# A change to a kernel

A Trainium2 kernel in raw Bass. Each change is traced through the code before it is run; then its result is given, and at the end why.

## The inputs

The reference program's inputs, by name, type and shape:

~~~text
x: float32 [32, 64, 256]
ctx_512: float32 [32, 1601, 128]
L0_xattn_Wq: float32 [256, 256]
L0_xattn_bq: float32 [256]
L0_xattn_Wk: float32 [128, 256]
L0_xattn_bk: float32 [256]
L0_xattn_Wv: float32 [128, 256]
L0_xattn_bv: float32 [256]
L0_xattn_Wo: float32 [256, 256]
L0_xattn_bo: float32 [256]
L0_attn_w_qkv: float32 [256, 768]
L0_ffn_gate_w: float32 [8, 256]
L0_ffn_rms_w: float32 [256]
L0_ffn_W1: float32 [8, 704, 256]
L0_ffn_W2: float32 [8, 704, 256]
L0_ffn_W3: float32 [8, 256, 704]
L1_xattn_Wq: float32 [256, 256]
L1_xattn_Wkv: float32 [512, 128]
L1_xattn_Wo: float32 [256, 256]
L1_attn_W_in: float32 [1024, 256]
L1_attn_W_out: float32 [256, 512]
L1_attn_conv_w_fwd: float32 [512, 4]
L1_attn_conv_b_fwd: float32 [512]
L1_attn_Wx_fwd: float32 [96, 512]
L1_attn_Wdt_fwd: float32 [512, 64]
L1_attn_bdt_fwd: float32 [512]
L1_attn_A_log_fwd: float32 [512, 16]
L1_attn_D_fwd: float32 [512]
L1_attn_conv_w_rev: float32 [512, 4]
L1_attn_conv_b_rev: float32 [512]
L1_attn_Wx_rev: float32 [96, 512]
L1_attn_Wdt_rev: float32 [512, 64]
L1_attn_bdt_rev: float32 [512]
L1_attn_A_log_rev: float32 [512, 16]
L1_attn_D_rev: float32 [512]
L1_ffn_wi_w: float32 [1024, 256]
L1_ffn_wo_w: float32 [256, 1024]
L1_ffn_lora_As: float32 [8, 16, 256]
L1_ffn_lora_Bs: float32 [8, 1024, 16]
L1_ffn_top_k_indices: int32 [2]
L1_ffn_top_k_values: float32 [2]
~~~

## The kernel

This version passes the check below. Parts that the changes do not touch are left out, as marked.

~~~python
import concourse.bass as bass
from concourse import mybir
from concourse.alu_op_type import AluOpType as ALU
from contextlib import ExitStack
F32 = mybir.dt.float32
F32R = mybir.dt.float32r
U32 = mybir.dt.uint32
I32 = mybir.dt.int32
ACT = mybir.ActivationFunctionType
AX = mybir.AxisListType
ds = bass.ds
P = 128
B, LQ, D = 32, 64, 256
LKV, DC = 1601, 128
H, DH = 16, 16
TOK = B * LQ
# ... lines 17 to 20 left out
TPB = NB // P
# ... lines 22 to 25 left out
NE, DE = 8, 704
FLT_MAX = 3.4028234663852886e38
SLOT_BLOCKS = (2 * TOK + NE * (P - 1)) // P
M_CONST_PARTS = [("rows_before", P), ("ones", P), ("experts", NE), ("tile_chain", NE * NT), ("whole_blocks", NT),
                 ("blocks", SLOT_BLOCKS), ("within", P), ("tokens", NT)]
M_CONST = sum(n for _, n in M_CONST_PARTS)
EC = -(-DE // P)
ELAST = DE - (EC - 1) * P
DI, NS, KC, R = 512, 16, 4, 64
# ... lines 35 to 39 left out
    def sb(name, shape, dt=F32):
        return ctx.enter_context(nc.sbuf_tensor(name, shape, dt))
    def ps(name, shape, dt=F32):
        return ctx.enter_context(nc.psum_tensor(name, shape, dt))
    def sem(name):
        s = ctx.enter_context(nc.semaphore(name))
        sem.taken.append(s)
        return s
    sem.taken = []
# ... lines 49 to 61 left out
def layer_norm(nc, tag, x_sb, xnT, ident, rms=None, rows=None, loads=None):
    UT = 4
    with ExitStack() as ctx:
        sb, ps, sem = alloc(nc, ctx)
# ... lines 66 to 87 left out
        def tile(t):
            return x_sb[:, ds(t, 1), :].rearrange("p a d -> p (a d)")
        def add_norm(dve, t):
            dve.wait_ge(xn_done, t + 1)
            nc.vector.tensor_scalar(tile(t), tile(t), gain[:, ds(t, 1)], offset[:, ds(t, 1)], ALU.mult, ALU.add)
# ... lines 93 to 97 left out
        def _(dve):
# ... lines 99 to 107 left out
            with dve.Fori(0, NT // UT) as turn:
                for j in range(UT):
                    t = turn * UT + j
                    nc.vector.bn_stats(stats[:, ds(t, 1), :].rearrange("p a s -> p (a s)"), tile(t)
# ... lines 112 to 130 left out
            with dve.Fori(0, NT // UT) as turn:
                for j in range(UT):
# ... lines 133 to 136 left out
                    nc.vector.tensor_scalar(xn[:, j, :], tile(t), moments[:, ds(t, 1), 0:1].rearrange("p a s -> p (a s)"),
                                            by[:, ds(t, 1)], ALU.subtract, ALU.mult).then_inc(xn_done, 1)
# ... lines 139 to 143 left out
        def _(act):
# ... lines 145 to 150 left out
            with act.Fori(0, NT // UT) as turn:
                for j in range(UT):
                    t = turn * UT + j
                    if rms is not None:
                        act.wait_ge(xn_done, t + 1)
                        nc.scalar.activation(rows[:, ds(t, 1), :].rearrange("p a d -> p (a d)"), xn[:, j, :], ACT.Copy)
                    act.wait_ge(transposed, t + UT + 1)
                    if rms is not None:
                        for c in range(KD):
                            ins = nc.scalar.activation(xnT[:, c, ds(t * P, P)], xT[:, j, c * P:(c + 1) * P],
                                                       ACT.Copy, scale=rms[:, c:c + 1])
                    else:
                        ins = nc.scalar.activation(xnT[:, :, ds(t * P, P)],
                                                   xT[:, j, 0:KD * P].rearrange("p (c n) -> p c n", c=KD), ACT.Copy)
# ... lines 165 to 177 left out
def cross_attention(nc, tag, x_sb, ident, pair_mask, ctxT, wq, wk, wv, wo, bq, bv, bo, source=None, returned=None):
# ... lines 179 to 241 left out
    ORDER = PROLOGUE + [op for s in range(STEPS) for op in step_ops(s)] + [("P", STEPS - 1), ("W", B // 2 - 1)]
    AT = {op: n for n, op in enumerate(ORDER)}
    READS = {"act": 0, "dve": 0}
    READ = []
# ... lines 246 to 249 left out
    with ExitStack() as ctx:
        sb, ps, sem = alloc(nc, ctx)
# ... lines 252 to 288 left out
        w_in = sem(f"{tag}_w_in")
# ... lines 290 to 310 left out
        def loads(sp):
# ... lines 312 to 324 left out
            sp.dma_start(wo_sb[:, :, :], wo).then_inc(w_in, 16)
            if bo is not None:
                sp.dma_start(bv_sb[:, :], bv).then_inc(w_in, 16)
                sp.dma_start(bo_sb[:, :], bo.partition_broadcast(P)).then_inc(w_in, 16)
        SPLITS = [(w * NB, NB if w < WIDE - 1 else LKV - w * NB) for w in range(WIDE)]
        def split_context(pool, b, w):
# ... lines 331 to 335 left out
            nc.gpsimd.tensor_tensor(raw_lo[of], raw[of], raw_hi[of].bitcast(F32), ALU.subtract).then_inc(raw_lo_done, 1)
        def split_weights(pool, n):
# ... lines 338 to 341 left out
            nc.gpsimd.tensor_tensor(low[:, :], full[:, :], high[:, :].bitcast(F32), ALU.subtract).then_inc(w_lo_done, 1)
# ... lines 343 to 402 left out
        def _(pe):
# ... lines 404 to 407 left out
            def bias_row(op):
                dst = open_bank(op)
                pe.wait_ge(w_in, 16 * NW)
# ... lines 411 to 445 left out
            def project_keys(op):
# ... lines 447 to 450 left out
                for m, (c, k0, kn) in enumerate(SHARES[n]):
                    kn += kn % 2
                    for i, (w, part) in enumerate(((wk_hi, raw_hi), (wk_lo, raw_hi), (wk_hi, raw_lo))):
# ... lines 454 to 456 left out
            def largest(op):
# ... lines 458 to 463 left out
                for m, (c, k0, kn) in enumerate(SHARES[n]):
# ... lines 465 to 475 left out
            def project_values(op):
# ... lines 477 to 480 left out
                for h, i in enumerate(tiles(g)):
                    for m, (part, w) in enumerate(((raw_hi, wv_hi), (raw_hi, wv_lo), (raw_lo, wv_hi))):
# ... lines 483 to 485 left out
            def project_out(op):
                dst = open_bank(op)
                pe.wait_ge(w_in, 16 * NW)
# ... lines 489 to 493 left out
            def weigh(op):
# ... lines 495 to 502 left out
                for h, i in enumerate(mine):
# ... lines 504 to 606 left out
        def _(act):
            def keep_keys(op):
# ... lines 609 to 613 left out
                nc.scalar.activation(kT[:, b % 2, c:c + m, k0:k0 + kn],
                                     bank(op)[:, 0:m * even].rearrange("p (c k) -> p c k", c=m)[:, :, 0:kn], ACT.Copy
                                     ).then_inc(act_free, 1)
            def keep_values(op):
# ... lines 618 to 620 left out
                nc.scalar.activation(
                    v_sb[rows, g, 0:n, :, 0:4:3, :].rearrange("p a h s d -> p (a h) s d"),
                    bank(op)[rows, 0:n * D].rearrange("p (a s d) -> p a s d", s=2, d=DH), ACT.Copy).then_inc(act_free, 1)
# ... lines 624 to 627 left out
            def keep_rows(pair):
                act.wait_ge(transposed, pair + 1)
                nc.scalar.activation(xnT[:, :, pair * 2 * P:(pair + 1) * 2 * P],
                                     score_ps[:, pair % 2, :].rearrange("p (c n) -> p c n", c=KD), ACT.Copy
# ... lines 632 to 645 left out
            def keep_later(op):
                pair = op[1]
                made(act, op)
                nc.scalar.activation(xnT[:, :, pair * 2 * P:(pair + 1) * 2 * P],
                                     bank(op).rearrange("p (c n) -> p c n", c=KD), ACT.Copy).then_inc(act_free, 1)
# ... lines 651 to 665 left out
            nc.scalar.activation(bq_scaled[:, :], bq_sb[:, :], ACT.Copy, scale=DH ** -0.5).then_inc(bq_done, 1)
# ... lines 667 to 713 left out
        def _(pool):
# ... lines 715 to 739 left out
            def fetch(t, i, done):
                prob, slot, slot_out = returned
                nc.gpsimd.indirect_dma_start(back[:, t % BACK, i, :], None, slot_out,
                                             bass.IndirectOffsetOnAxis(ap=slot[:, i, t:t + 1], axis=0)).then_inc(done, 16)
            if returned is not None:
                for t in range(UT):
                    for i in range(2):
                        fetch(t, i, front_returned)
# ... lines 748 to 768 left out
            for s in range(STEPS):
# ... lines 770 to 780 left out
                if s in RETURNED_AT:
                    t = RETURNED_AT[s]
                    pool.wait_ge(second_added, t - BACK + 1)
                    fetch(t, s % 2, late_returned[t % BACK])
# ... lines 785 to 789 left out
        def _(dve):
# ... lines 791 to 852 left out
            def keep_bias(op):
                made(dve, op)
                dve.wait_ge(w_in, 16 * NW)
# ... lines 856 to 943 left out
def self_attention(nc, x_sb, ident, a):
# ... lines 945 to 948 left out
    with ExitStack() as ctx:
        sb, ps, sem = alloc(nc, ctx)
# ... lines 951 to 961 left out
        w_in = sem("s_w_in")
        def loads(sp):
            sp.dma_start(w_sb[:, :, :], a["s_w"]).then_inc(w_in, 16)
            sp.dma_start(mask[:, :], a["s_mask"]).then_inc(w_in, 16)
# ... lines 966 to 1048 left out
        def _(pe):
# ... lines 1050 to 1106 left out
            pe.wait_ge(w_in, 32)
# ... lines 1108 to 1121 left out
        def _(act):
            def keep(t):
# ... lines 1124 to 1126 left out
                for h in range(2):
                    nc.scalar.activation(qz[:, t % 2, :, h, :],
                                         qk_ps[:, 0:KD, :].rearrange("p c (s q) -> p (c s) q", q=LQ), ACT.Copy,
                                         scale=mask[:, h:h + 1])
                nc.scalar.activation(kT[:, t % 2, :, :], qk_ps[:, KD:2 * KD, :], ACT.Copy).then_inc(kept, 1)
            def keep_values(t):
# ... lines 1133 to 1135 left out
                for s in range(2):
                    ins = nc.scalar.activation(v_sb[rows_of(s), t % VB, :, s, :],
                                               value_ps[rows_of(s), 0:D].rearrange("p (a d) -> p a d", d=2 * DH), ACT.Copy)
                ins.then_inc(v_done, 1)
            def keep_turned(t, half):
# ... lines 1141 to 1143 left out
                nc.scalar.activation(pT[:, t % 2, half * HALF:(half + 1) * HALF, :], pT_ps[:, :, :], ACT.Copy
# ... lines 1145 to 1151 left out
            def keep_rows(t):
# ... lines 1153 to 1155 left out
                nc.scalar.activation(xnT[:, t % 2, :, :], normed_rows().rearrange("p (c n) -> p c n", c=KD), ACT.Copy
# ... lines 1157 to 1174 left out
            act.wait_ge(w_in, 32)
# ... lines 1176 to 1192 left out
        def _(dve):
            def shift(t):
# ... lines 1195 to 1200 left out
                nc.vector.tensor_tensor(
# ... lines 1202 to 1204 left out
                    ALU.subtract).then_inc(shift_done, 1)
            def divide(t):
# ... lines 1207 to 1217 left out
                for s in range(2):
                    for h in range(2):
                        own = rows_of(h)
                        to = o_sb[rows_of(s), t % 2, :, :].rearrange("p (c j h) d -> p h j c d", c=KD, h=2)[:, h]
                        weights = recip[own, :, s].rearrange("p (j c d) -> p j c d", c=KD, d=1)
                        ins = nc.vector.tensor_tensor(
                            to, pv_ps[own, :, s, h * DH:(h + 1) * DH].rearrange("p (j c) d -> p j c d", c=KD),
# ... lines 1225 to 1244 left out
def experts(nc, x_sb, ident, a, prob, slot, slot_out, rows_out, rows_in):
    with ExitStack() as ctx:
        sb, ps, sem = alloc(nc, ctx)
        w1 = sb("m_w1", [P, NE, KD, DE])
        w2 = sb("m_w2", [P, NE, KD, DE])
        w3 = sb("m_w3", [P, NE, EC, D])
        rms_w = sb("m_rms_w", [P, KD])
        block_expert = sb("m_block_expert", [P, SLOT_BLOCKS], I32)
        normed_rows = nc.dram_tensor("m_normed_rows", (TOK, D), F32, kind="Internal").ap()
        slot_token = sb("m_slot_token", [P, SLOT_BLOCKS], U32)
        block_rows = sb("m_block_rows", [P, 2, D])
        rms_in = sem("m_rms_in")
        w_in = sem("m_w_in")
        stored = [sem(f"m_stored{j}") for j in range(2)]
        sem.taken.extend([rows_out] + rows_in)
        with ExitStack() as inner:
            route(nc, inner, x_sb, ident, a, w1, w2, w3, rms_w, prob, slot, block_expert, normed_rows,
                  slot_token, block_rows, rms_in, w_in, rows_out, rows_in)
        expert_blocks(nc, ctx, sem, ident, w1, w2, w3, rms_w, block_expert, normed_rows, slot_token, block_rows, slot_out,
                      w_in, rows_in, stored)
# ... lines 1265 to 1267 left out
def route(nc, ctx, x_sb, ident, a, w1, w2, w3, rms_w, prob, slot, block_expert, normed_rows,
          slot_token, block_rows, rms_in, w_in, rows_out, rows_in):
    sb, ps, sem = alloc(nc, ctx)
# ... lines 1271 to 1305 left out
    both = sb("m_both", [P, NE, NT])
    upto = sb("m_upto", [P, NE, NT])
    before = sb("m_before", [P, NE, NT])
# ... lines 1309 to 1319 left out
    in_block = sb("m_in_block", [P, 2, NT, SLOT_BLOCKS])
    at_place = xnT[:, :, :].rearrange("p c n -> p (c n)").rearrange("p (i t n) -> p i t n", i=2, t=NT)
    ended = sb("m_ended", [P, SLOT_BLOCKS, NE])
    expert_f = sb("m_expert_f", [P, SLOT_BLOCKS])
# ... lines 1324 to 1348 left out
    def _(sp):
# ... lines 1350 to 1352 left out
        for e in range(NE):
            for dst, src in ((w1, a["m_w1"]), (w2, a["m_w2"]), (w3, a["m_w3"])):
                sp.dma_start(dst[:, e, :, :], src[e, :, :, :]).then_inc(w_in, 16)
    @block.tensor
    def _(pe):
# ... lines 1358 to 1391 left out
        for i in range(2):
            for t in range(NT):
                if t % PART == 0:
                    pe.wait_ge(placed, i * 2 + t // PART + 1)
                ins = nc.tensor.matmul(gate_ps[:, 0:SLOT_BLOCKS], at_place[:, i, t, :], in_block[:, i, t, :],
# ... lines 1397 to 1399 left out
    def _(act):
# ... lines 1401 to 1404 left out
        for k in range(KD):
            ins = nc.scalar.activation(gate_scaled[:, k, :], gate_w[:, k, :], ACT.Copy, scale=rms_w[:, k:k + 1])
# ... lines 1407 to 1411 left out
        for pair in range(PAIRS):
            act.wait_ge(transposed, pair + 1)
            nc.scalar.activation(xnT[:, :, pair * 2 * P:(pair + 1) * 2 * P],
                                 xT_ps[:, pair % 2, :].rearrange("p (c n) -> p c n", c=KD), ACT.Copy).then_inc(copied, 1)
# ... lines 1416 to 1421 left out
    def _(dve):
# ... lines 1423 to 1456 left out
        for t in range(NT):
            nc.vector.tensor_scalar(rows[:, t, :], x_sb[:, t, :], moments[:, t, 0:1], scale[:, t:t + 1],
                                    ALU.subtract, ALU.mult).then_inc(rows_done, 1)
        dve.wait_ge(rows_done, NT)
        for t in range(NT):
            nc.vector.tensor_scalar(x_sb[:, t, :], x_sb[:, t, :], gain[:, t:t + 1], offset[:, t:t + 1], ALU.mult, ALU.add)
        dve.wait_ge(c_in, 32)
        dve.wait_ge(logits_done, 1)
        link(nc.vector.tensor_copy(logits[:, :, :].rearrange("p t e -> p (t e)"), gate_ps[:, 0:NT * NE]))
        best(logits, 0, first)
        link(nc.vector.scalar_tensor_tensor(logits[:, :, :], first[:, :, :], -FLT_MAX, logits[:, :, :],
                                            ALU.mult, ALU.add))
        best(logits, 1, second)
        nc.vector.tensor_tensor(gap[:, :], top[:, 1, :], top[:, 0, :], ALU.subtract).then_inc(gap_done, 1)
        link(nc.vector.tensor_tensor(both[:, :, :].rearrange("p e t -> p t e"), first[:, :, :], second[:, :, :], ALU.add))
        link(nc.vector.tensor_tensor_scan(upto[:, :, :].rearrange("p e t -> p (e t)"), cols["tile_chain"],
                                          both[:, :, :].rearrange("p e t -> p (e t)"), 0.0, ALU.mult, ALU.add))
        nc.vector.tensor_tensor(before[:, :, :], upto[:, :, :], both[:, :, :], ALU.subtract).then_inc(before_done, 1)
        dve.wait_ge(e_done, 1)
        link(nc.vector.tensor_scalar(denom[:, :], expo[:, :], 1.0, None, ALU.add))
        link(nc.vector.reciprocal(prob[:, 0, :], denom[:, :]))
        link(nc.vector.tensor_tensor(prob[:, 1, :], expo[:, :], prob[:, 0, :], ALU.mult))
        dve.wait_ge(prefix_done, 1)
        link(nc.vector.tensor_copy(count[:, :], count_ps[:, 0:NE]))
        link(nc.vector.tensor_tensor(over[:, :, :], over_tiles(count[:, :]),
                                     cols["whole_blocks"].rearrange("p (e t) -> p e t", e=1).broadcast_to([P, NE, NT]),
                                     ALU.is_gt))
        link(nc.vector.tensor_reduce(blocks[:, :], over[:, :, :], AX.X, ALU.add))
        link(nc.vector.tensor_tensor_scan(block_end[:, :], cols["ones"][:, 0:NE], blocks[:, :], 0.0, ALU.mult, ALU.add))
        link(nc.vector.tensor_tensor(base[:, :], block_end[:, :], blocks[:, :], ALU.subtract))
        link(nc.vector.tensor_scalar(base[:, :], base[:, :], float(P), None, ALU.mult))
        link(nc.vector.tensor_tensor(place[:, :, :], prefix_ps[:, 0:NE * NT].rearrange("p (e t) -> p e t", e=NE),
                                     over_tiles(base[:, :]), ALU.add))
        for i, hot in enumerate((first, second)):
            link(nc.vector.tensor_tensor(mine[:, i, :, :], place[:, :, :], hot[:, :, :].rearrange("p t e -> p e t"),
                                         ALU.mult))
            link(nc.vector.tensor_reduce(slot_f[:, i, :], mine[:, i, :, :].rearrange("p e t -> p t e"), AX.X, ALU.add))
        link(nc.vector.tensor_scalar(slot_block[:, :, :], slot_f[:, :, :], 1.0 / P, -(P - 1.0) / (2 * P), ALU.mult, ALU.add))
        link(nc.vector.tensor_scalar(slot_block[:, :, :], slot_block[:, :, :], ROUND, None, ALU.add))
        link(nc.vector.tensor_scalar(slot_block[:, :, :], slot_block[:, :, :], -ROUND, None, ALU.add))
        link(nc.vector.scalar_tensor_tensor(slot_within[:, :, :], slot_block[:, :, :], -float(P), slot_f[:, :, :],
                                            ALU.mult, ALU.add))
        for i in range(2):
            link(nc.vector.tensor_tensor(
                in_block[:, i, :, :], slot_block[:, i, :].rearrange("p (t b) -> p t b", b=1).broadcast_to([P, NT, SLOT_BLOCKS]),
                cols["blocks"].rearrange("p (t b) -> p t b", t=1).broadcast_to([P, NT, SLOT_BLOCKS]), ALU.is_equal))
            nc.vector.tensor_tensor(
                in_block[:, i, :, :], in_block[:, i, :, :],
                cols["tokens"].rearrange("p (t b) -> p t b", b=1).broadcast_to([P, NT, SLOT_BLOCKS]), ALU.mult)
            for t in range(0, NT, PART):
                nc.vector.tensor_tensor(
                    at_place[:, i, t:t + PART, :],
                    slot_within[:, i, t:t + PART].rearrange("p (t n) -> p t n", n=1).broadcast_to([P, PART, P]),
                    cols["within"].rearrange("p (t n) -> p t n", t=1).broadcast_to([P, PART, P]), ALU.is_equal
                ).then_inc(placed, 1)
        nc.vector.tensor_copy(slot[:, :, :], slot_f[:, :, :])
        link(nc.vector.tensor_tensor(
            ended[:, :, :], block_end[:, :].rearrange("p (b e) -> p b e", b=1).broadcast_to([P, SLOT_BLOCKS, NE]),
            cols["blocks"].rearrange("p (b e) -> p b e", e=1).broadcast_to([P, SLOT_BLOCKS, NE]), ALU.is_le))
        dve.wait_ge(tokens_found, 1)
        nc.vector.tensor_copy(slot_token[:, :], gate_ps[:, 0:SLOT_BLOCKS]).then_inc(tokens_done, 1)
        link(nc.vector.tensor_reduce(expert_f[:, :], ended[:, :, :], AX.X, ALU.add))
        link(nc.vector.tensor_scalar(expert_f[:, :], expert_f[:, :], float(NE - 1), None, ALU.min))
        nc.vector.tensor_copy(block_expert[:, :], expert_f[:, :])
    @block.gpsimd
    def _(pool):
        for t in range(0, NT, PART):
            pool.wait_ge(rows_done, t + PART)
            nc.gpsimd.dma_start(normed_rows.rearrange("(t p) d -> p t d", p=P)[:, t:t + PART, :],
                                rows[:, t:t + PART, :]).then_inc(rows_out, 16)
        pool.wait_ge(rows_out, 32)
        pool.wait_ge(tokens_done, 1)
        for b in range(2):
            fetch_block(nc, normed_rows, slot_token, block_rows, b).then_inc(rows_in[b], 16)
def expert_blocks(nc, ctx, outer_sem, ident, w1, w2, w3, rms_w, block_expert, normed_rows, slot_token, rows, slot_out,
                  w_in, rows_in, stored):
    sb, ps, sem = alloc(nc, ctx)
    HN = DE // 2
    y_hi = sb("m_y_hi", [P, 2, KD, P], F32R)
    y_lo = sb("m_y_lo", [P, 2, KD, P], F32R)
    w_hi = sb("m_w_hi", [P, 4, KD, HN], F32R)
# ... lines 1538 to 1544 stand in the diff
    mul_ps = ps("m_mul_ps", [P, 2, NB])
    hT_ps = ps("m_hT_ps", [P, 2, NB])
    out_ps = ps("m_out_ps", [P, NB])
    rows_turned = sem("m_rows_turned")
    y_hi_done = sem("m_y_hi_done")
    yT_done = sem("m_yT_done")
    w_hi_done = sem("m_w_hi_done")
    w_lo_done = sem("m_w_lo_done")
    w_used = sem("m_w_used")
# ... lines 1554 to 1560 stand in the diff
    block = open_block(nc, ctx, sem)
    WARM = 24
    LAST = SLOT_BLOCKS - 1
    LOOPED = (SLOT_BLOCKS - 2) // 2
    CB = NB // P
    def steps(engine, step):
        for b in range(2):
            step(0, b, b)
        with engine.Fori(1, LOOPED) as pair:
            for j in range(2):
                step(pair, j, None)
        for b in range(2 * LOOPED, SLOT_BLOCKS):
            step(b // 2, b % 2, b)
    def expert(engine, n):
        return engine.value_load(block_expert[0:1, ds(n, 1)], min_val=0, max_val=NE - 1)
    def quarter(g, e):
        return (w1, w2)[g // 2][:, ds(e, 1), :, g % 2 * HN:(g % 2 + 1) * HN].rearrange("p e k n -> p (e k) n")
    def exists(b, ahead):
        return b is None or b + ahead <= LAST
    @block.sync
    def _(sp):
        def step(pair, j, b):
            n = pair * 2 + j
            sp.wait_ge(out_done, n + 1)
            sp.dma_start(slot_out.rearrange("(b p) d -> b p d", p=P)[ds(n, 1), :, :].rearrange("b p d -> p (b d)"),
                         out[:, j, :]).then_inc(stored[j], 16)
        steps(sp, step)
        for j in range(2):
            sp.wait_ge(stored[j], 16 * ((SLOT_BLOCKS + 1 - j) // 2))
    @block.tensor
    def _(pe):
        def turn_rows(pair, j):
            n = pair * 2 + j
            pe.wait_ge(rows_in[j], pair * 16 + 16)
            pe.wait_ge(yT_done, n)
            for c in range(KD):
                ins = nc.tensor.transpose(yT_ps[:, c * P:(c + 1) * P], rows[:, j, c * P:(c + 1) * P], ident[:, :])
            ins.then_inc(rows_turned, 1)
        def products(pair, j):
            n = pair * 2 + j
            pe.wait_ge(yT_done, n + 1)
            pe.wait_ge(h_done, n)
            for g in range(4):
                pe.wait_ge(w_lo_done, n * 4 + g + 1)
                dst = (up_ps, mul_ps)[g // 2]
                for k in range(KD):
                    for m, (y, w) in enumerate(((y_hi, w_hi), (y_hi, w_lo), (y_lo, w_hi))):
                        ins = nc.tensor.matmul(dst[:, g % 2, 0:HN], y[:, j, k, :], w[:, g, k, :], start=k == 0 and m == 0,
                                               stop=k == KD - 1 and m == 2)
                ins.then_inc(w_used, 1)
# ... lines 1611 to 1617 stand in the diff
                                          h[:, :, :].rearrange("p a n -> p (a n)")[:, c * P:c * P + m], ident[:, :])
                if c in (CB - 1, EC - 1):
                    ins.then_inc(h_turned, 1)
            if exists(b, 1):
                products(pair + (1 if j else 0), 1 - j)
# ... lines 1623 to 1635 stand in the diff
        turn_rows(0, 0)
        turn_rows(0, 1)
        pe.wait_ge(w_in, 16 * 3 * NE)
        products(0, 0)
        steps(pe, step)
    @block.scalar
    def _(act):
        def take_rows(n, j):
            act.wait_ge(rows_turned, n + 1)
            for c in range(KD):
                ins = nc.scalar.activation(y_hi[:, j, c, :], yT_ps[:, c * P:(c + 1) * P], ACT.Copy, scale=rms_w[:, c:c + 1])
            ins.then_inc(y_hi_done, 1)
        def round_quarters(n, of, free):
            e = expert(act, n)
            for g in of:
                if free:
                    act.wait_ge(w_used, n * 4 - 4 + g + 1)
                nc.scalar.activation(w_hi[:, g, :, :], quarter(g, e), ACT.Copy).then_inc(w_hi_done, 1)
        def silu(n):
            act.wait_ge(w_used, n * 4 + 4)
            act.wait_ge(h_done, n)
            nc.scalar.activation(gate[:, :, :], up_ps[:, :, 0:HN], ACT.Silu).then_inc(gate_done, 1)
        def step(pair, j, b):
# ... lines 1659 to 1666 stand in the diff
                silu(n + 1)
            if exists(b, 2):
                take_rows(n + 2, j)
                round_quarters(n + 2, range(3, 4), True)
        take_rows(0, 0)
        act.wait_ge(w_in, 16 * 3 * NE)
        round_quarters(0, range(4), False)
        take_rows(1, 1)
        round_quarters(1, range(3), True)
        silu(0)
        round_quarters(1, range(3, 4), True)
        steps(act, step)
    @block.vector
    def _(dve):
        def keep_rest(n, j):
            dve.wait_ge(y_hi_done, n + 1)
            for c in range(KD):
                ins = nc.vector.scalar_tensor_tensor(y_lo[:, j, c, :], yT_ps[:, c * P:(c + 1) * P], rms_w[:, c:c + 1],
                                                     y_hi[:, j, c, :].bitcast(F32), ALU.mult, ALU.subtract)
            ins.then_inc(yT_done, 1)
        def rest_of_quarters(n, of):
            e = expert(dve, n)
            for g in of:
                dve.wait_ge(w_hi_done, n * 4 + g + 1)
                nc.vector.tensor_tensor(w_lo[:, g, :, :], quarter(g, e), w_hi[:, g, :, :].bitcast(F32), ALU.subtract
                                        ).then_inc(w_lo_done, 1)
        def hidden(n):
            dve.wait_ge(gate_done, n + 1)
            dve.wait_ge(h_turned, n * 2)
# ... lines 1696 to 1705 stand in the diff
                hidden(n + 1)
            if exists(b, 2):
                keep_rest(n + 2, j)
                rest_of_quarters(n + 2, range(3, 4))
            dve.wait_ge(out_made, n + 1)
            if b is None or b > 1:
                dve.wait_ge(stored[j], pair * 16)
            nc.vector.tensor_copy(out[:, j, :], out_ps[:, 0:D]).then_inc(out_done, 1)
        keep_rest(0, 0)
        rest_of_quarters(0, range(4))
        keep_rest(1, 1)
        rest_of_quarters(1, range(3))
        hidden(0)
        rest_of_quarters(1, range(3, 4))
# ... lines 1720 to 1728 stand in the diff
        zs = sb("b_zs", [P, CI, TOK])
        xc = sb("b_xc", [P, 2, CI, TOK])
        xdbl = sb("b_xdbl", [R + 2 * NS, 2, TOK])
        wdt = sb("b_wdt", [R, 2, DI])
        wout = sb("b_wout", [P, CI, D])
        vecs = sb("b_vecs", [P, 2, CI, KC + 3])
        a_log = sb("b_a_log", [P, 2, CI, NS])
        b_rows = nc.dram_tensor("b_b_rows", (2, NS, TOK), F32, kind="Internal").ap()
        dir_in = outer_sem("b_dir_in")
        project(nc, x_sb, ident, a, zs, xc, xdbl, wdt, wout, vecs, a_log, b_rows, dir_in)
        recur(nc, ctx, outer_sem, x_sb, ident, zs, xc, xdbl, wdt, wout, vecs, a_log, b_rows, a["f_index"], index, index_in)
def by_sequence(ap):
    return ap.rearrange("p (s l) -> p s l", l=LQ)
def project(nc, x_sb, ident, a, zs, xc, xdbl, wdt, wout, vecs, a_log, b_rows, dir_in):
    SEQ = NB // LQ
    DIR_LOADS = 9
    ROWS = R + 2 * NS
    WARM = 24
    UT = NB // P
    TAPS = 2 * (KC - 1)
    with ExitStack() as ctx:
        sb, ps, sem = alloc(nc, ctx)
        xnT = sb("b_xnT", [P, KD, TOK])
        xn = sb("b_xn", [P, UT, D])
        stats = sb("b_stats", [P, NT, 6])
        moments = sb("b_moments", [P, NT, 2])
        std = sb("b_std", [P, NT])
        rstd = sb("b_rstd", [P, NT])
        offset = sb("b_offset", [P, NT])
        eps = sb("b_eps", [P, 1])
        warm = sb("b_warm", [P, 1])
        win = sb("b_win", [P, KD, 2 * DI])
        wx = sb("b_wx", [P, 2, CI, R + 2 * NS])
        xpad = sb("b_xpad", [P, 2, SEQ, PADL])
        w_in = sem("b_win_in")
        def loads(sp):
            sp.dma_start(win[:, :, :], a["b_win"]).then_inc(w_in, 16)
            sp.dma_start(wout[:, :, :], a["b_wout"]).then_inc(dir_in, 16)
            for d, tag in enumerate("fr"):
                sp.dma_start(wx[:, d, :, :], a[f"b{tag}_wx"]).then_inc(dir_in, 16)
                sp.dma_start(wdt[:, d, :], a[f"b{tag}_wdt"]).then_inc(dir_in, 16)
                sp.dma_start(vecs[:, d, :, :], a[f"b{tag}_vecs"]).then_inc(dir_in, 16)
                sp.dma_start(a_log[:, d, :, :], a[f"b{tag}_a_log"]).then_inc(dir_in, 16)
        xT_ps = ps("b_xT_ps", [P, 2, NB])
        x_ps = ps("b_x_ps", [P, 2, NB])
        z_ps = ps("b_z_ps", [P, 2, NB])
        dbl_ps = ps("b_dbl_ps", [ROWS, 2, NB])
        eps_done = sem("b_eps_done")
        stats_done = sem("b_stats_done")
        moments_done = sem("b_moments_done")
        std_done = sem("b_std_done")
        rstd_done = sem("b_rstd_done")
        offset_done = sem("b_offset_done")
        xn_done = sem("b_xn_done")
        transposed = sem("b_transposed")
        copied = sem("b_copied")
        begun = sem("b_begun")
        zeroed = sem("b_zeroed")
        x_done = sem("b_x_done")
        z_done = sem("b_z_done")
        x_moved = sem("b_x_moved")
        z_moved = sem("b_z_moved")
        conv_step = sem("b_conv_step")
        xc_done = sem("b_xc_done")
        dbl_done = sem("b_dbl_done")
        rows_done = sem("b_rows_done")
        rows_out = sem("b_rows_out")
        block = open_block(nc, ctx, sem)
        @block.sync
        def _(sp):
            loads(sp)
            with sp.Fori(0, NBLK) as blk:
                for d in range(2):
                    tokens = ds(blk * NB, NB)
                    sp.wait_ge(rows_done, blk * 2 + d + 3)
                    sp.dma_start(b_rows[d, :, tokens], xdbl[R:R + NS, d, tokens]).then_inc(rows_out, 16)
            sp.wait_ge(rows_out, NBLK * 2 * 16)
        @block.tensor
        def _(pe):
            def turn(pair):
# ... lines 1809 to 1820 left out
            pe.wait_ge(w_in, 16)
# ... lines 1822 to 1824 left out
            def to_rows(blk):
                pe.wait_ge(dir_in, 16 * DIR_LOADS)
                for d in range(2):
                    pe.wait_ge(xc_done, blk * (2 * CI) + 2 * CI)
                    pe.wait_ge(rows_done, blk * 2 + d + 1)
                    for c in range(CI):
                        ins = nc.tensor.matmul(dbl_ps[:, d, :], wx[:, d, c, :], xc[:, d, c, ds(blk * NB, NB)],
                                               start=c == 0, stop=c == CI - 1)
                    ins.then_inc(dbl_done, 1)
            def input_block(blk):
                pe.wait_ge(copied, 2 * blk + 2)
                for c in range(CI):
                    for i, (dst, moved, done) in enumerate(((x_ps, x_moved, x_done), (z_ps, z_moved, z_done))):
# ... lines 1838 to 1851 left out
        def _(act):
# ... lines 1853 to 1862 left out
            def keep_rows(pair):
                act.wait_ge(transposed, pair + 1)
                nc.scalar.activation(xnT[:, :, pair * 2 * P:(pair + 1) * 2 * P],
                                     xT_ps[:, pair % 2, :].rearrange("p (c n) -> p c n", c=KD), ACT.Copy
# ... lines 1867 to 1872 left out
            def take_rows(blk):
                for d in range(2):
                    act.wait_ge(dbl_done, blk * 2 + d + 1)
                    nc.scalar.activation(xdbl[:, d, ds(blk * NB, NB)], dbl_ps[:, d, :], ACT.Copy).then_inc(rows_done, 1)
# ... lines 1877 to 1883 left out
            def input_block(blk):
                for c in range(CI):
# ... lines 1886 to 1889 left out
                    nc.scalar.activation(xpad[:, c % 2, :, KC - 1:KC - 1 + LQ], by_sequence(x_ps[:, c % 2, :]), ACT.Copy
# ... lines 1891 to 1962 left out
def recur(nc, ctx, outer_sem, x_sb, ident, zs, xc, xdbl, wdt, wout, vecs, a_log, b_rows, f_index, index, index_in):
    sb, ps, sem = alloc(nc, ctx)
# ... lines 1965 to 1968 left out
    READ = (0, 3, 2)
# ... lines 1970 to 2044 left out
    AT = {use: n for n, use in enumerate(USES)}
    READS = {"act": 0, "dve": 0}
    READ_AT = {}
    for use in USES:
# ... lines 2049 to 2059 left out
    SUM_AT = {s: n + 1 for n, s in enumerate(SUMS)}
# ... lines 2061 to 2082 left out
    def _(pe):
# ... lines 2084 to 2090 left out
        def turn_rows():
            own = slice(R, R + 2 * NS)
            for d in range(2):
                dst = open_bank(("rows", d))
                for t in range(NT):
                    ins = nc.tensor.transpose(dst[:, t * 2 * NS:(t + 1) * 2 * NS], xdbl[own, d, t * P:(t + 1) * P],
                                              ident[own, own])
# ... lines 2098 to 2168 left out
    def _(act):
# ... lines 2170 to 2181 left out
        def read_tile(k, r):
# ... lines 2183 to 2186 left out
            nc.scalar.activation(read[:, r, :], bank(use), ACT.Copy, scale=c_of(k, READ[r])).then_inc(act_free, 1)
# ... lines 2188 to 2226 left out
        for d in range(2):
            made(act, ("rows", d))
            nc.scalar.activation(c_turned[:, d, :, :], bank(("rows", d)).rearrange("p (t r) -> p t r", r=2 * NS)[:, :, NS:],
                                 ACT.Copy).then_inc(act_free, 1)
# ... lines 2231 to 2385 left out
def feed_forward(nc, x_sb, ident, a, out, index, i_in):
# ... lines 2387 to 2390 left out
    with ExitStack() as ctx:
        sb, ps, sem = alloc(nc, ctx)
# ... lines 2393 to 2422 left out
        out_ps = ps("f_out_ps", [P, TPB // 2, 2, D])
# ... lines 2424 to 2469 left out
        def _(sp):
            experts = [sp.value_load(index[0:1, k:k + 1], min_val=0, max_val=NE - 1) for k in range(TOPK)]
            for k, e in enumerate(experts):
                sp.dma_start(lora_a[:, :, k * RANK:(k + 1) * RANK], a["f_lora_a"][ds(e, 1), :, :, :].rearrange("e p c r -> p (e c) r")
# ... lines 2474 to 2476 left out
            for k, e in enumerate(experts):
                for i in range(COPIES):
                    at = i * TR + k * RANK
                    sp.dma_start(lora_b[at:at + RANK, :], a["f_lora_b"][ds(e, 1), :, :].rearrange("e r f -> r (e f)")
# ... lines 2481 to 2487 left out
        def _(pe):
# ... lines 2489 to 2498 left out
            def lower(blk):
                pe.wait_ge(a_lo_done, 1)
                pe.wait_ge(x_lo_done, 2 * blk + 2)
                for k in range(KD):
                    for m, (w, xs) in enumerate(((a_hi, x_hi), (a_lo, x_hi), (a_hi, x_lo))):
# ... lines 2504 to 2506 left out
            def common(n):
# ... lines 2508 to 2514 left out
                for i in range(KD):
                    for m, (w, xs) in enumerate(((wi_hi, x_hi), (wi_lo, x_hi), (wi_hi, x_lo))):
# ... lines 2517 to 2533 left out
            def down(n):
# ... lines 2535 to 2540 left out
                for i in range(TPB):
                    rows = slice(i * P, (i + 1) * P)
                    for m, (hs, w) in enumerate(((h_hi, wo_hi), (h_hi, wo_lo), (h_lo, wo_hi))):
                        ins = nc.tensor.matmul(out_ps[:, i // 2, i % 2, :], hs[:, c, rows], w[:, c, :],
# ... lines 2545 to 2567 left out
        def _(act):
# ... lines 2569 to 2572 left out
            def split_x(blk):
                for j in range(2):
                    act.wait_ge(turned, 2 * blk + j + 1)
                    nc.scalar.activation(x_hi[:, blk % 2, :, pair(j)], turn_ps[:, j, :].rearrange("p (c n) -> p c n", c=KD),
                                         ACT.Copy).then_inc(x_hi_done, 1)
            def split_low(blk):
                act.wait_ge(low_made, blk + 1)
                nc.scalar.activation(low[:, blk % 2, :], turn_ps[0:ROWS, 0, :], ACT.Copy).then_inc(low_hi_done, 1)
            def split_wi(q):
                act.wait_ge(wi_in[q // 2], 16)
                nc.scalar.activation(wi_hi[:, :, WQ[q]], wi[:, :, WQ[q]], ACT.Copy).then_inc(wi_hi_done, 1)
# ... lines 2584 to 2588 left out
            def split_h(n):
# ... lines 2590 to 2592 left out
                nc.scalar.activation(h_hi[:, n % CF, :], h[:, n % 2, :], ACT.Copy).then_inc(h_hi_done, 1)
# ... lines 2594 to 2602 left out
            nc.scalar.activation(
                a_hi[:, :, :, :], lora_a[:, :, :].rearrange("p c (i r) -> p c i r", i=1).broadcast_to([P, KD, COPIES, TR]),
                ACT.Copy).then_inc(a_hi_done, 1)
            act.wait_ge(v_in, 32)
            act.wait_ge(lora_b_in, 16 * TOPK * COPIES)
            nc.scalar.activation(b_mix[:, 0, :], lora_b[:, :], ACT.Copy, scale=sign[:, 0:1]).then_inc(b_hi_done, 1)
            nc.scalar.activation(b_mix[:, 1, :], lora_b[:, :], ACT.Copy, scale=sign[:, 1:2]).then_inc(b_hi_done, 1)
# ... lines 2610 to 2627 left out
        def _(pool):
            for q in range(4):
                pool.wait_ge(wi_hi_done, q + 1)
                nc.gpsimd.tensor_tensor(wi_lo[:, :, WQ[q]], wi[:, :, WQ[q]], wi_hi[:, :, WQ[q]].bitcast(F32), ALU.subtract
                                        ).then_inc(wi_lo_done, 1)
            pool.wait_ge(wo_in, 16)
            for q in range(4):
                nc.gpsimd.tensor_copy(wo_hi[:, WOQ[q], :], wo[:, WOQ[q], :]).then_inc(wo_hi_done, 1)
                pool.wait_ge(wo_hi_done, q + 1)
                nc.gpsimd.tensor_tensor(wo_lo[:, WOQ[q], :], wo[:, WOQ[q], :], wo_hi[:, WOQ[q], :].bitcast(F32), ALU.subtract
                                        ).then_inc(wo_lo_done, 1)
        @block.vector
        def _(dve):
# ... lines 2641 to 2647 left out
            def normalise(blk):
# ... lines 2649 to 2653 left out
                for t in range(blk * TPB, (blk + 1) * TPB):
                    nc.vector.tensor_scalar(xn[:, t % TPB, :], x_sb[:, t, :], moments[:, t, 0:1], rstd[:, t:t + 1],
                                            ALU.subtract, ALU.mult).then_inc(xn_done, 1)
            def split_x(blk):
                for j in range(2):
                    dve.wait_ge(x_hi_done, 2 * blk + j + 1)
                    nc.vector.tensor_tensor(x_lo[:, blk % 2, :, pair(j)], turn_ps[:, j, :].rearrange("p (c n) -> p c n", c=KD),
                                            x_hi[:, blk % 2, :, pair(j)].bitcast(F32), ALU.subtract).then_inc(x_lo_done, 1)
            def split_low(blk):
                rows = slice((COPIES - 1) * TR, ROWS)
                dve.wait_ge(low_hi_done, blk + 1)
                nc.vector.tensor_tensor(low[rows, blk % 2, :], turn_ps[rows, 0, :], low[rows, blk % 2, :].bitcast(F32),
                                        ALU.subtract).then_inc(low_done, 1)
            def split_b(i):
                rows = slice(TR, 2 * TR)
                dve.wait_ge(b_hi_done, i + 1)
                nc.vector.scalar_tensor_tensor(b_mix[rows, i, :], lora_b[rows, :], sign[rows, i:i + 1],
                                               b_mix[rows, i, :].bitcast(F32), ALU.mult, ALU.subtract).then_inc(b_lo_done, 1)
# ... lines 2672 to 2684 left out
            def split_h(n):
                dve.wait_ge(h_hi_done, n + 1)
                nc.vector.tensor_tensor(h_lo[:, n % CF, :], h[:, n % 2, :], h_hi[:, n % CF, :].bitcast(F32), ALU.subtract
                                        ).then_inc(h_lo_done, 1)
            def add(blk):
                dve.wait_ge(h_used, (blk + 1) * CF)
                for i in range(TPB):
                    t = blk * TPB + i
                    nc.vector.tensor_tensor(x_sb[:, t, :], out_ps[:, i // 2, i % 2, :], x_sb[:, t, :], ALU.add
# ... lines 2694 to 2699 left out
            nc.vector.tensor_tensor(
                a_lo[:, :, :, :], lora_a[:, :, :].rearrange("p c (i r) -> p c i r", i=1).broadcast_to([P, KD, COPIES, TR]),
                a_hi[:, :, :, :].bitcast(F32), ALU.subtract).then_inc(a_lo_done, 1)
# ... lines 2703 to 2724 left out
def program(nc, a, out):
    with ExitStack() as ctx:
        sb, ps, sem = alloc(nc, ctx)
# ... lines 2728 to 2735 left out
        slot_out = nc.dram_tensor("m_slot_out", (SLOT_BLOCKS * P, D), F32, kind="Internal").ap()
# ... lines 2737 to 2746 left out
def more_layouts(i, arr):
# ... lines 2748 to 2753 left out
    const = {"rows_before": np.triu(np.ones((P, P), f), 1), "ones": np.ones(P, f), "experts": np.arange(NE, dtype=f) - NE,
             "tile_chain": np.tile(np.arange(NT) > 0, NE), "whole_blocks": P * np.arange(NT),
             "blocks": np.arange(SLOT_BLOCKS), "within": np.arange(P),
# ... lines 2757 to 2760 left out
    w3 = np.zeros((NE, EC * P, D), f)
    w3[:, :DE] = i["L0_ffn_W3"].transpose(0, 2, 1)
    arr["m_w3"] = w3.reshape(NE, EC, P, D).transpose(0, 2, 1, 3)
# ... lines 2764 to 2811 left out
~~~

## The check

Each version is built for the chip and then run in the instruction-level simulator with its race detector on. The run must end, and the outputs must be finite and agree with the reference within bounds. A version can fail by a data race, a semaphore race, a deadlock, NaN or inf, wrong values, a read of memory that it has not written, or a refusal by the build. The simulator fills memory that was never written with NaN and refuses most reads of bytes that still belong to an earlier tile.

## Change 1, to the kernel above

~~~diff
--- before.py
+++ after.py
@@ -1538,7 +1538,12 @@
     w_lo = sb("m_w_lo", [P, 4, KD, HN], F32R)
     gate = sb("m_gate", [P, 2, HN])
     h = sb("m_h", [P, 2, HN])
-    hT = sb("m_hT", [P, EC, P])
+    SPLIT = 3
+    hT = sb("m_hT", [P, EC - SPLIT, P])
+    hT_hi = sb("m_hT_hi", [P, SPLIT, P], F32R)
+    hT_lo = sb("m_hT_lo", [P, SPLIT, P], F32R)
+    w3_hi = sb("m_w3_hi", [P, 2, SPLIT, D], F32R)
+    w3_lo = sb("m_w3_lo", [P, 2, SPLIT, D], F32R)
     out = sb("m_out", [P, 2, D])
     yT_ps = ps("m_yT_ps", [P, NB])
     up_ps = ps("m_up_ps", [P, 2, NB])
@@ -1554,7 +1559,10 @@
     gate_done = sem("m_gate_done")
     h_done = sem("m_h_done")
     h_turned = sem("m_h_turned")
+    hT_hi_done = sem("m_hT_hi_done")
     hT_done = sem("m_hT_done")
+    w3_hi_done = sem("m_w3_hi_done")
+    w3_lo_done = sem("m_w3_lo_done")
     out_made = sem("m_out_made")
     out_done = sem("m_out_done")
     sem.taken.extend(outer_sem.taken)
@@ -1611,7 +1619,7 @@
         def step(pair, j, b):
             n = pair * 2 + j
             pe.wait_ge(h_done, n + 1)
-            pe.wait_ge(hT_done, n * 2)
+            pe.wait_ge(hT_done, n * 3)
             for c in range(EC):
                 m = ELAST if c == EC - 1 else P
                 ins = nc.tensor.transpose(hT_ps[0:m, c // CB, c % CB * P:(c % CB + 1) * P],
@@ -1623,13 +1631,18 @@
             if exists(b, 2):
                 turn_rows(pair + 1, j)
             e = pe.value_load(block_expert[0:1, ds(n, 1)], min_val=0, max_val=NE - 1)
-            pe.wait_ge(hT_done, n * 2 + 2)
+            pe.wait_ge(hT_done, n * 3 + 3)
+            pe.wait_ge(w3_lo_done, n + 1)
             pe.wait_ge(out_done, n)
             for c in range(EC):
                 m = ELAST if c == EC - 1 else P
-                ins = nc.tensor.matmul(out_ps[:, 0:D], hT[0:m, c, :],
-                                       w3[0:m, ds(e, 1), c, :].rearrange("p e n -> p (e n)"),
-                                       start=c == 0, stop=c == EC - 1)
+                if c < SPLIT:
+                    for i, (left, right) in enumerate(((hT_hi, w3_hi), (hT_hi, w3_lo), (hT_lo, w3_hi))):
+                        nc.tensor.matmul(out_ps[:, 0:D], left[:, c, :], right[:, j, c, :], start=c == 0 and i == 0, stop=False)
+                else:
+                    ins = nc.tensor.matmul(out_ps[:, 0:D], hT[0:m, c - SPLIT, :],
+                                           w3[0:m, ds(e, 1), c, :].rearrange("p e n -> p (e n)"),
+                                           start=False, stop=c == EC - 1)
             ins.then_inc(out_made, 1)
         for n in range(WARM):
             nc.tensor.transpose(out_ps[:, 0:P], ident[:, :], ident[:, :])
@@ -1659,8 +1672,9 @@
             n = pair * 2 + j
             act.wait_ge(h_turned, n * 2 + 1)
             act.wait_ge(out_made, n)
-            nc.scalar.activation(hT[:, 0:CB, :].rearrange("p c n -> p (c n)"), hT_ps[:, 0, :], ACT.Copy
-                                 ).then_inc(hT_done, 1)
+            nc.scalar.activation(hT_hi[:, :, :].rearrange("p c n -> p (c n)"), hT_ps[:, 0, 0:SPLIT * P], ACT.Copy
+                                 ).then_inc(hT_hi_done, 1)
+            nc.scalar.activation(hT[:, 0, :], hT_ps[:, 0, SPLIT * P:CB * P], ACT.Copy).then_inc(hT_done, 1)
             if exists(b, 2):
                 round_quarters(n + 2, range(3), True)
             if exists(b, 1):
@@ -1696,10 +1710,13 @@
             nc.vector.tensor_tensor(h[:, :, :], mul_ps[:, :, 0:HN], gate[:, :, :], ALU.mult).then_inc(h_done, 1)
         def step(pair, j, b):
             n = pair * 2 + j
+            dve.wait_ge(hT_hi_done, n + 1)
+            nc.vector.tensor_tensor(hT_lo[:, :, :].rearrange("p c n -> p (c n)"), hT_ps[:, 0, 0:SPLIT * P],
+                                    hT_hi[:, :, :].rearrange("p c n -> p (c n)").bitcast(F32), ALU.subtract
+                                    ).then_inc(hT_done, 1)
             dve.wait_ge(h_turned, n * 2 + 2)
-            dve.wait_ge(out_made, n)
-            nc.vector.tensor_copy(hT[:, CB, :], hT_ps[:, 1, 0:P])
-            nc.vector.tensor_copy(hT[0:ELAST, CB + 1, :], hT_ps[0:ELAST, 1, P:2 * P]).then_inc(hT_done, 1)
+            nc.vector.tensor_copy(hT[:, CB - SPLIT, :], hT_ps[:, 1, 0:P])
+            nc.vector.tensor_copy(hT[0:ELAST, CB + 1 - SPLIT, :], hT_ps[0:ELAST, 1, P:2 * P]).then_inc(hT_done, 1)
             if exists(b, 2):
                 rest_of_quarters(n + 2, range(3))
             if exists(b, 1):
@@ -1720,9 +1737,23 @@
         steps(dve, step)
     @block.gpsimd
     def _(pool):
-        for b in range(2, SLOT_BLOCKS):
+        def fetch(b):
             pool.wait_ge(rows_turned, b - 1)
             fetch_block(nc, normed_rows, slot_token, rows, b).then_inc(rows_in[b % 2], 16)
+        def split_w3(b):
+            e = pool.value_load(block_expert[0:1, b:b + 1], min_val=0, max_val=NE - 1)
+            own = w3[:, ds(e, 1), 0:SPLIT, :].rearrange("p e c n -> p (e c) n")
+            if b >= 2:
+                pool.wait_ge(out_made, b - 1)
+            nc.gpsimd.tensor_copy(w3_hi[:, b % 2, :, :], own).then_inc(w3_hi_done, 1)
+            pool.wait_ge(w3_hi_done, b + 1)
+            nc.gpsimd.tensor_tensor(w3_lo[:, b % 2, :, :], own, w3_hi[:, b % 2, :, :].bitcast(F32), ALU.subtract
+                                    ).then_inc(w3_lo_done, 1)
+        pool.wait_ge(w_in, 16 * 3 * NE)
+        for b in range(SLOT_BLOCKS):
+            split_w3(b)
+            if b + 2 < SLOT_BLOCKS:
+                fetch(b + 2)
 def mamba(nc, x_sb, ident, a, index, index_in):
     with ExitStack() as ctx:
         sb, _, outer_sem = alloc(nc, ctx)
~~~

### Trace

1. Hunks in order.
 - Buffers: `hT` shrinks to EC-3 chunks. `hT_hi`, `hT_lo` [P,3,P] and `w3_hi`, `w3_lo` [P,2,3,D] are new, all F32R.
 - Semaphores: `hT_hi_done`, `w3_hi_done`, `w3_lo_done` are new.
 - PE: the `hT_done` waits become n*3 and n*3+3, a `w3_lo_done` wait is added, and chunks 0..2 become three F32R products each.
 - ACT: one copy of `hT_ps[:, 0, :]` becomes two, columns 0:384 into `hT_hi` and 384:512 into `hT`.
 - DVE: a subtraction reads `hT_ps[:, 0, 0:384]`; the `out_made` wait goes; the two bank-1 copies get new indices.
 - Pool: `split_w3(b)` is added, and the fetches are interleaved with it.

2. Shapes. EC = ceil(704/128) = 6, ELAST = 704-640 = 64, CB = 512/128 = 4. SLOT_BLOCKS = (4096+1016)//128 = 39. `hT` holds chunks 3, 4, 5 at indices 0, 1, 2. ACT writes index 0, DVE writes CB-SPLIT = 1 and CB+1-SPLIT = 2, and PE reads c-SPLIT = 0, 1, 2 with m = 64 on the last. Every byte read is written under its own name.

3. Space, in bytes per partition: w1 and w2 45056 each, w3 49152, x_sb 16*256*4 = 16384, w_hi and w_lo 11264 each, y_hi and y_lo 2048 each, gate and h 2816 each, out 2048, block_rows 2048, new hT group 4608, new w3 halves 12288. The sum is 208896. The identity (512), the two block tables (156 each), `rms_w` (8), `prob` and `slot` (about 256) bring it to about 209984. The usable space is about 208 KiB, about 212,800 bytes, leaving about 2,800. Lines 2728 to 2735 may hold further lasting tensors and are left out; the printed names fit.

4. Is the `hT_done` count right? Each block gives three increments: ACT's second copy, DVE's subtraction, DVE's last copy. Block 0 ends at 3, block 1 at 6, block 38 at 117. PE waits n*3 before rewriting `hT_ps` and n*3+3 before the products. No wait accepts a partial count, and block n+1 cannot increment before `h_turned` of n+1, which follows the wait for n*3+3. Order among the three does not matter.

5. DVE lost `dve.wait_ge(out_made, n)`. Can it overwrite `hT` or `hT_lo` while PE reads block n-1? It first passes `dve.wait_ge(hT_hi_done, n + 1)`. The ACT copy that increments this follows `act.wait_ge(out_made, n)` on ACT's queue. The removed wait is inherited through ACT, so this closes.

6. Pool slots. At b = 0 and 1 both slots are fresh. At b = 2, `pool.wait_ge(out_made, 1)` means that block 0's products are done; at b = 38 it waits for 37, so block 36 is done, the same slot. PE reads `right[:, j, c, :]` with j = n%2 after `w3_lo_done` >= n+1. The low half waits `w3_hi_done` >= b+1, which the Trainium skill's GPSIMD page would ask for only across cores. `pool.wait_ge(w_in, 16 * 3 * NE)` is 384, all 24 loads. This closes.

7. Deadlock? `fetch(b + 2)` follows `split_w3(b)`. PE's step n needs rows n+2 for `turn_rows`, so it needs `split_w3(n)`, which waits for `out_made` n-1, ended in step n-2. For n = 2 that is step 0. `fetch(n+2)` waits `rows_turned` n+1, and row block n was turned two steps back. At n = 38 no fetch remains. DVE needs only the first ACT copy of its own step. There is no cycle.

8. Operands. Pool touches only SBUF. DVE's subtraction has one PSUM and one SBUF input, which the rule of one PSUM tensor input allows. Only the first product has start set, and the last has stop. Pool now traces 39 `value_load` calls; whether the builder recycles their registers is not printed.

9. Bank access. Is `hT_ps` bank 0 held by one engine at a time? `hT_ps` is [P, 2, 512] fp32, so each middle index is exactly one 2 KiB bank. The new ACT lines are:
 `nc.scalar.activation(hT_hi..., hT_ps[:, 0, 0:SPLIT * P]...).then_inc(hT_hi_done, 1)`
 `nc.scalar.activation(hT[:, 0, :], hT_ps[:, 0, SPLIT * P:CB * P]...).then_inc(hT_done, 1)`
 DVE starts `hT_ps[:, 0, 0:SPLIT * P]` on `hT_hi_done`, raised by the first of these. The second ACT read needs no further wait.

10. For n = 0: ACT finishes the first copy, `hT_hi_done` = 1, DVE begins a 384-column read of bank 0, and ACT's next instruction reads columns 384:512 of the same bank on all 128 partitions. Nothing orders these two. `hT_done` gathers both only at PE. The same holds at n = 20 and n = 38. The Trainium skill's PSUM page says that two different engines on one bank and quadrant collide, ScalarE read with VectorE read included, even at disjoint columns, and that colliding reads mostly return wrong data.

11. Does a line keep them apart? Before the change ACT read bank 0 and DVE read only bank 1. `keep_rest` reads `yT_ps` only after the last ACT copy increments `y_hi_done`. In `feed_forward`, `split_x` moves ACT to the other bank while DVE reads. Here the increment sits on the first of two ACT reads, so no line separates them. PE's transposes of chunks 4 and 5 go to bank 1 and do not matter.

12. Weighing. Counts, slots, the lost wait and waiting cycles close. Steps 3 and 8 leave small doubts about space and registers. The fault met first is the unordered pair of reads of `hT_ps` bank 0 by ACT and DVE, present in every block. The forecast is a PSUM bank conflict, with doubt only over whether the detector counts read against read.

Verdict before the run: it fails with a data race (chance of passing: 33 in 100).

### Result

The version failed with a data race.

~~~text
PsumBankConflict: PSUM bank conflict (core 0): DVE READ(m_hT_ps) and the earlier Activation READ(m_hT_ps) both use PSUM bank 5, partitions 0-31, and nothing orders them: the earlier instruction is Activation instruction #1129 and engine DVE is only synchronized with Activation instructions through #1128.
Prior Instruction I-28629 : ACT Activation out=[dt.float32@m_hT_set:[[384, 128], [1, 128]]] in=[dt.float32@m_hT_ps_set+384:[[1024, 128], [1, 128]], 0, 1, 0] func=ActivationFunctionType.Copy  update:S[m_hT_done]++1
Current Instruction I-29071 : DVE TensorTensor wait:S[m_hT_hi_done]>=1 out=[dt.float32r@m_hT_lo_set:[[384, 128], [1, 384]]] in=[dt.float32@m_hT_ps_set:[[1024, 128], [1, 384]], dt.float32@m_hT_hi_set:[[384, 128], [1, 384]]] op=AluOpType.subtract  update:S[m_hT_done]++1
~~~

## Trying a fix

Steps 9 to 11 found this. Activation #1129 is the `m_hT_ps+384` read that raises `hT_done`; #1128 is the last one that DVE's `hT_hi_done` wait covers. That increment can sit on ACT's last bank-0 read; swapping the two copies supplies this and keeps every count.

~~~diff
--- before.py
+++ after.py
@@ -1673,7 +1673,7 @@
             act.wait_ge(h_turned, n * 2 + 1)
             act.wait_ge(out_made, n)
+            nc.scalar.activation(hT[:, 0, :], hT_ps[:, 0, SPLIT * P:CB * P], ACT.Copy).then_inc(hT_done, 1)
             nc.scalar.activation(hT_hi[:, :, :].rearrange("p c n -> p (c n)"), hT_ps[:, 0, 0:SPLIT * P], ACT.Copy
                                  ).then_inc(hT_hi_done, 1)
-            nc.scalar.activation(hT[:, 0, :], hT_ps[:, 0, SPLIT * P:CB * P], ACT.Copy).then_inc(hT_done, 1)
             if exists(b, 2):
                 round_quarters(n + 2, range(3), True)
~~~

ACT's queue is in order, so `hT_hi_done` >= n+1 now implies that both bank-0 reads are over before DVE starts. `hT_done` still gains three per block, and ACT's `out_made` wait still precedes both copies, so DVE inherits it. No space or semaphore is added. The remaining risk is a fault that the first one hid in the Pool split or its accesses; its waits close on a recount, so a pass is likely. Chance of passing: 88 in 100.

The patched version passed the check.

The run confirms that raising `hT_hi_done` after both Activation reads removes the reported conflict and that nothing else in the change fails this check; the patched version was not run on a chip. This is a cure: DVE's unchanged wait now orders a pair that had no order. The swap gives up only the overlap of DVE's subtraction with Activation's copy into `hT`, which one bank does not allow. No other printed place needs the same repair.

## Why change 1 failed

The deciding rule is the check's own, and the Trainium skill's PSUM page agrees: two engines may not access one bank and quadrant at once, ScalarE read against VectorE read included, and disjoint columns do not help. In the kernel before the change Activation read only bank 0 of `hT_ps` and DVE only bank 1. A chip would be harmed whenever the reads overlap (not run).

The trace in hindsight. Steps 9 and 10 decided it, and both hold.

Step 7 is false in "DVE needs only the first ACT copy of its own step": the printed step also waits `h_turned` for `n * 2 + 2` and `out_made` for n + 1, and its helpers wait `w_hi_done`, `gate_done` and `y_hi_done`. The pair found is unaffected.

The result settles step 12's doubt: read against read counts. The patched version keeps the same tensors and `value_load` calls, so the space left open in step 3, over left-out lines, and the registers of step 8 sufficed in that check. The recounted sums, 208896 and 209984, hold.

To carry over. When two engines access one PSUM bank in the same quadrant, reads included, check that waits order every access of the one against every access of the other, disjoint columns notwithstanding. Where one engine is to follow several compute accesses of the other, as after a read is split in two, one wait covers them all if its semaphore is raised by the last of them, by a later compute instruction of that engine or by a drain after them, not by a nop trailing them with no wait or drain between.
